# A change to a kernel

A Trainium2 kernel in raw Bass. Each change is traced through the code before it is run; then its result is given, and at the end why.

## The inputs

From the reference program:

~~~python
kernel_name = 'mk_conv_preact_d4_conv_nchw32_r4_824ed0'
~~~

The reference program's inputs, by name, type and shape:

~~~text
x: float32 [16, 32, 64, 64]
L0_conv_weights_r: float32 [4, 32, 32, 8, 16]
L0_conv_weights_i: float32 [4, 32, 32, 8, 16]
L1_conv_gain: float32 [1, 6]
L2_conv_weight: float32 [32, 32, 5, 5]
L3_conv_weights: float32 [32, 32, 64, 64]
~~~

## The kernel

This version passes the check below. Parts that the changes do not touch are left out, as marked.

~~~python
from contextlib import ExitStack
import numpy as np
import concourse.bass as bass
from concourse import mybir
F32 = mybir.dt.float32
F16 = mybir.dt.float16
I32 = mybir.dt.int32
ALU = mybir.AluOpType
ACT = mybir.ActivationFunctionType
AX = mybir.AxisListType
B, C, N = 16, 32, 64
P = 128
Q = B * C // P
IB = P // C
PIX = N * N
CH = 512
NCH = PIX // CH
ROWS = CH // N
SLOT = N // 2
# ... lines 20 to 25 left out
KX = sum(len(b) for b in L0_BLOCKS)
SLOT_AT = [[8 * (f // 2) + 2 * k + f % 2 for k in range(4)] for f in range(SLOT // 4)]
# ... lines 28 to 35 left out
def constants():
# ... lines 37 to 40 left out
    out["ident"] = np.eye(P)
    out["pair"] = np.kron(np.eye(P // 2), np.full((2, 2), 0.5))
    def two(m, k=2):
        return np.kron(np.eye(k), m)
    kt = np.arange(KT)
    fw = np.stack([np.cos(ang * np.outer(n, kt)), -np.sin(ang * np.outer(n, kt))], 1)
    out["l0_fw"] = two(fw.reshape(N, 2 * KT))
    kx = np.array(sum(L0_BLOCKS, []))
    out["l0_fh"] = complex_matrix(n, kx, -1.0)
    out["l0_ih"] = np.concatenate([complex_matrix(kx, n, 1.0) / N, np.zeros((P - 2 * KX, P))])
    iw = np.stack([np.cos(ang * np.outer(kt, n)), -np.sin(ang * np.outer(kt, n))], 1) * 2 / N
    iw[0] /= 2
    iw[0, 1] = 0
    out["l0_iw"] = two(iw.reshape(2 * KT, N), 4)
    s = np.arange(SLOT)
    fw = np.stack([np.cos(ang * np.outer(n, s)), -np.sin(ang * np.outer(n, s))], 1)
    fw[:, 1, 0] = (-1.0) ** n
    out["l3_fw"] = two(fw.reshape(N, 2 * SLOT))
    out["l3_fh"] = complex_matrix(n, n, -1.0).reshape(P, N, 2).transpose(0, 2, 1).reshape(P, P)
    out["l3_ih"] = complex_matrix(n, n, 1.0) / N
# ... lines 61 to 67 stand in the diff
        for m in range(SLOT):
            at = half * SLOT + m
            if m:
                f0[:, half, at, 0], f0[:, half, at, 1] = np.cos(ang * n * m), -np.sin(ang * n * m)
                i0[at, 0, :, half], i0[at, 1, :, half] = 2 * np.cos(ang * n * m) / N, -2 * np.sin(ang * n * m) / N
            else:
# ... lines 74 to 80 stand in the diff
    th = 2 * np.pi / PS * (np.outer(y, y) + np.outer(x, x))
    d = np.concatenate([np.cos(th), np.sin(th)], 0) / PS
    out["l1_dft"] = np.concatenate([d, d], 1)
    out["l1_same"] = np.kron(np.eye(2), np.ones((PS * PS, PS * PS)))
    ky = np.minimum(y, PS - y).astype(np.float32)
    kx8 = np.minimum(x, PS - x).astype(np.float32)
    r = np.sqrt(ky ** 2 + kx8 ** 2).astype(np.float32)
    r = np.clip(r / np.float32(np.sqrt(2.0 * (PS // 2) ** 2) + 1e-08), 0, 1).astype(f)
    centers = np.linspace(0.0, 1.0, NB)
    w = np.maximum(1.0 - np.abs(r[None] - centers[:, None]) / (1.0 / (NB - 1)), 0)
    w = w / (w.sum(0, keepdims=True) + 1e-08)
    out["l1_band"] = np.concatenate([w, w], 1)
    out["l1_high"] = np.concatenate([(r >= 0.6), (r >= 0.6)]).astype(f)[:, None]
# ... lines 94 to 97 left out
    out["l1_pick"] = np.stack([np.eye(P)[:, 16 * s:16 * s + 16] for s in range(PS)], 1).reshape(P, P)
    out["l1_spread"] = np.concatenate([np.kron(np.eye(B)[:, IB * q:IB * q + IB], np.ones((1, C)))
                                       for q in range(Q)], 1)
    out["ks_fw"] = np.tile(out["l3_fw"][0:N, 0:N].reshape(N, 2, SLOT)[:, :, sum(SLOT_AT, [])].reshape(N, N), (2, 1))
    out["ks_fh"], out["ks_fh0"] = (np.tile(out[k].reshape(N, 2, P), (2, 1, 1)) for k in ("l3_fh", "l3_fh0"))
# ... lines 103 to 110 left out
def kernel_tiles(w):
    w = w.reshape(C // IB, 2, 2, C // 2, 2, N, N)
    return w.transpose(0, 4, 6, 3, 1, 2, 5).reshape(C // IB, P, PIX)
def complex_matrix(a, b, sign):
# ... lines 115 to 117 left out
    return m.reshape(2 * len(a), 2 * len(b))
class Program:
    def __init__(self, nc, ctx, ins, out):
        self.nc, self.ins, self.out, self.names = nc, ins, out, set()
        self.ctx = ctx
        self.X = self.sb(ctx, "X", [P, Q, PIX])
        self.ident = self.sb(ctx, "ident", [P, P])
# ... lines 125 to 134 left out
        self.banks = ctx.enter_context(nc.psum_tensor("bank", [P, 8, CH], F32))
        self.psum = [self.banks[:, i] for i in range(8)]
        self.zero = self.sb(ctx, "zero", [P, 1])
        self.pace = self.sem("pace")
        self.kf = nc.dram_tensor("kf", (SLOT // 4, P, 2, C // IB, IB * N), F32, kind="Internal").ap()
        self.kf_stored = [self.sem(f"kf_stored{p}") for p in range(2)]
        self.xf = nc.dram_tensor("xf", (Q, 2, C, KT, KX * 2 * IB), F32, kind="Internal").ap()
    def sb(self, ctx, name, shape, dt=F32):
        return ctx.enter_context(self.nc.sbuf_tensor(name, shape, dt))
    def sem(self, name):
        assert name not in self.names
        self.names.add(name)
        return self.ctx.enter_context(self.nc.semaphore(name))
    def keep_warm(self, pe, n):
        for _ in range(n):
            pe.transpose(self.psum[7][:, 0:P], self.ident[:], self.ident[:])
    def chunk_stats(self, dve, q, c, step):
        dve.sem_inc(self.pace, 1)
        dve.bn_stats(self.bn[:, c, :], self.X[:, q, c * CH:(c + 1) * CH]).then_inc(step, 1)
    def group_stats(self, dve, q, step):
        at = (NCH + 2) * q
# ... lines 156 to 160 left out
        dve.scalar_tensor_tensor(self.st[:, q, 1:2], self.mv[:, 0:1], self.mv[:, 0:1], self.mv[:, 1:2],
                                 ALU.mult, ALU.add).then_inc(step, 1)
        dve.wait_ge(step, at + NCH + 2)
    def stats_stage(self, name, loads=(), copies=()):
        summed, read, deviation, done = (self.sem(f"{name}_{x}") for x in ("sum", "var", "dev", "norm"))
        gm, sm = self.gm, self.psum[0]
        const = self.sem(f"{name}_const")
        with self.nc.Block() as block:
            @block.sync
            def _(sp):
                for t, n in loads:
                    sp.dma_start(t[:], self.ins[n]).then_inc(const, 16)
                for to, of in copies:
                    sp.dma_start(to, of).then_inc(const, 16)
                if loads or copies:
                    sp.wait_ge(const, 16 * (len(loads) + len(copies)))
            @block.tensor
            def _(pe):
                pe.matmul(sm[:, 0:2 * Q], self.pair[:], self.st[:].rearrange("p q t -> p (q t)"),
                          start=True, stop=True).then_inc(summed, 1)
            @block.scalar
            def _(act):
                act.wait_ge(read, 4)
                act.activation(self.sd[:], self.var[:], ACT.Sqrt, bias=self.eps[:, 0:1]).then_inc(deviation, 1)
            @block.vector
            def _(dve):
                dve.wait_ge(summed, 1)
                dve.tensor_copy(gm[:].rearrange("p q t -> p (q t)"), sm[:, 0:2 * Q]).then_inc(read, 1)
                dve.wait_ge(read, 1)
                dve.tensor_tensor(self.var[:], gm[:, :, 0], gm[:, :, 0], ALU.mult).then_inc(read, 1)
                dve.wait_ge(read, 2)
                dve.tensor_tensor(self.var[:], gm[:, :, 1], self.var[:], ALU.subtract).then_inc(read, 1)
                dve.wait_ge(read, 3)
                dve.tensor_scalar(self.var[:], self.var[:], 0.0, None, ALU.max).then_inc(read, 1)
                dve.wait_ge(deviation, 1)
                dve.reciprocal(self.rstd[:], self.sd[:]).then_inc(done, 1)
                dve.wait_ge(done, 1)
                dve.scalar_tensor_tensor(self.shift[:], gm[:, :, 0], -1.0, self.rstd[:], ALU.mult, ALU.mult)
# ... lines 199 to 205 left out
def kernel_spectra_stage(pr, loads, filt):
    nc, ps = pr.nc, pr.psum
    tiles = C // IB
    QUADS = SLOT // 4
    const, loaded = pr.sem("ks_const"), [pr.sem(f"ks_load{p}") for p in range(2)]
    x_loaded, layer_const = pr.sem("ks_x"), pr.sem("ks_layer_const")
    turned, rows_read = pr.sem("ks_turned"), pr.sem("ks_rows_read")
    made, made_read = pr.sem("ks_made"), pr.sem("ks_made_read")
    stored, step, eps = pr.kf_stored, pr.sem("ks_step"), pr.sem("ks_eps")
    x_groups = pr.ins["x"].rearrange("(q b) c h w -> q (b c) (h w)", b=IB)
    with ExitStack() as ctx:
# ... lines 217 to 221 left out
        with nc.Block() as block:
            @block.sync
            def _(sp):
                for t, n in ((pr.ident, "ident"), (pr.pair, "pair"), (fw, "ks_fw"), (fh, "ks_fh"), (fh0, "ks_fh0")):
                    sp.dma_start(t[:], pr.ins[n]).then_inc(const, 16)
                def load(n, p):
                    sp.dma_start(src[p][:].rearrange("p c m x -> p (c m x)"), pr.ins["L3_conv_weights"][n]
                                 ).then_inc(loaded[p], 16)
                for p in range(2):
                    load(p, p)
                with sp.Fori(0, Q - 1) as i:
                    sp.dma_start(pr.X[:, i, :], x_groups[i]).then_inc(x_loaded, 16)
                    for p in range(2):
                        sp.wait_ge(turned, START + 8 * i + 4 * p + 4)
                        load(2 * i + p + 2, p)
                sp.dma_start(pr.X[:, Q - 1, :], x_groups[Q - 1]).then_inc(x_loaded, 16)
                filt.load(sp)
                for t, n in loads:
                    sp.dma_start(t[:], pr.ins[n]).then_inc(layer_const, 16)
                sp.wait_ge(layer_const, 16 * len(loads))
            @block.tensor
            def _(pe):
                def transform_rows(n, p, m, nth):
                    if m == 0:
                        pe.wait_ge(loaded[p], 16 * nth + 16)
                    for g in range(2):
# ... lines 248 to 253 left out
                        last.then_inc(turned, 1)
                def transform_columns(n, p, u):
                    if u == 0:
                        pe.wait_ge(rows_read, START + 8 * n + 8)
                    pe.wait_ge(made_read, START + 4 * n + u - 1)
                    banks = [ps[4 + 2 * (u % 2) + j] for j in range(2)]
                    def product(f, m, j, part, slots, mats):
                        half, at = slice(j * N, (j + 1) * N), SLOT * part + 4 * f
# ... lines 262 to 271 left out
                    last.then_inc(made, 1)
                def tile(n, p, nth):
                    transform_rows(n, p, 0, nth)
                    for u in (0, 1):
                        transform_columns(n - 1, 1 - p, u)
                    transform_rows(n, p, 1, nth)
                    for u in (2, 3):
                        transform_columns(n - 1, 1 - p, u)
                pe.sem_inc(turned, START)
                pe.sem_inc(made, START)
# ... lines 282 to 291 left out
            def _(dve):
# ... lines 293 to 296 left out
                with dve.Fori(0, tiles // 2) as i:
                    for p in range(2):
                        n = 2 * i + p
                        for m in range(2):
# ... lines 301 to 305 left out
                            if m == 0:
                                dve.wait_ge(made, START + 4 * n - 4)
                            for g in range(2):
                                dve.wait_ge(turned, START + 4 * n + 2 * m + g + 1)
# ... lines 310 to 316 left out
            def _(act):
                act.sem_inc(made_read, START)
                for p in range(2):
                    act.sem_inc(stored[p], START)
                with act.Fori(0, tiles // 2) as i:
                    for p in range(2):
                        n = 2 * i + p
                        act.wait_ge(stored[p], START + 32 * i)
                        for u in range(4):
                            act.wait_ge(made, START + 4 * n + u + 1)
# ... lines 327 to 329 left out
                            c.then_inc(made_read, 1)
                        act.wait_ge(made_read, START + 4 * n + 4)
                        for part in range(2):
                            act.dma_start(pr.kf[:, :, part, n, :].rearrange("s p n -> p s n"),
                                          spec[p][:, :, part].rearrange("p s o k -> p s (o k)")).then_inc(stored[p], 16)
class Forward:
    def __init__(self, pr, ctx, name, mats, slot_at, rows_by_act, norm_by_act, norm_by_dve):
        self.pr, self.slot_at = pr, slot_at
        self.norm_by_act, self.norm_by_dve = norm_by_act, norm_by_dve
        self.by = [1 if j % 2 and rows_by_act else 0 for j in range(NCH)]
        self.fw, self.fh, self.fh0 = mats
        self.turned, self.turned_read, self.high, self.made, self.kept = (
            pr.sem(f"{name}_{n}") for n in ("turned", "turned_read", "high", "made", "kept"))
        self.ready = [pr.sem(f"{name}_ready{c}") for c in range(NCH)]
        self.rows_read = [pr.sem(f"{name}_rows_read{e}") for e in range(2)]
        self.S = len(slot_at)
# ... lines 346 to 351 left out
    def wait_rows(self, pe, q, j):
        for e in range(2):
            n = self.by[:j + 1].count(e)
            if n:
                pe.wait_ge(self.rows_read[e], self.by.count(e) * q + n)
    def products(self, pe):
        ps, S, G, RW = self.pr.psum, self.S, self.G, self.RW
# ... lines 359 to 363 left out
        pe.sem_inc(self.turned, START)
        self.pr.keep_warm(pe, 7)
        with pe.Fori(0, Q) as q:
            def turn(j):
                pe.wait_ge(self.ready[j], q + 1)
                if j >= 4:
                    pe.wait_ge(self.turned_read, G * q + j - 3)
                for k in range(4):
                    at = (4 * j + k) * P
                    m = pe.transpose(ps[j % 4][:, k * P:(k + 1) * P], self.src[:, at:at + P], self.pr.ident[:])
                m.then_inc(self.turned, 1)
# ... lines 375 to 422 left out
        pr, ps, S, G = self.pr, self.pr.psum, self.S, self.G
# ... lines 424 to 461 left out
    def low_parts(self, dve):
        pr, ps, S, G = self.pr, self.pr.psum, self.S, self.G
        def normalise(q, c):
            at = slice(c * CH, (c + 1) * CH)
            dve.tensor_scalar(self.src[:, at], pr.X[:, q, at], pr.rstd[:, bass.ds(q, 1)], pr.shift[:, bass.ds(q, 1)],
                              ALU.mult, ALU.add).then_inc(self.ready[c], 1)
        def group(q, more):
# ... lines 469 to 471 left out
            for j in range(NCH):
                dve.wait_ge(self.high, G * q + j + 1)
                dve.tensor_tensor(self.tl[j % 4][:], ps[j % 4][:], self.th[j % 4][:], ALU.subtract
                                  ).then_inc(self.turned_read, 1)
# ... lines 476 to 480 left out
            for s in range(S):
                dve.wait_ge(self.high, G * q + NCH + s + 1)
                at = slice(4 * s, 4 * s + 4)
                dve.tensor_tensor(self.cl[:, :, at].rearrange("p b s c -> p s b c"),
                                  ps[s % 4][:].rearrange("p (s b c) -> p s b c", s=4, b=IB),
                                  self.ch[:, :, at].rearrange("p b s c -> p s b c"), ALU.subtract
                                  ).then_inc(self.turned_read, 1)
# ... lines 488 to 493 left out
def l0_forward_stage(pr, filt, mats, xb, wb, w_loaded, xb_loaded, y):
    nc, ps = pr.nc, pr.psum
    negated, moved = pr.sem("f0_negated"), [pr.sem(f"f0_moved{g}") for g in range(2)]
    S = KT // 4
    with ExitStack() as ctx:
# ... lines 499 to 501 left out
        xm = [pr.sb(ctx, "f0_xm", [P, 2, S, KX, 2, IB]),
              y.rearrange("p t x r b -> p (t x r b)")[:, 0:size].rearrange(
                  "p (t s x r b) -> p t s x r b", t=2, s=S, x=KX, r=2)]
        with nc.Block() as block:
# ... lines 506 to 529 left out
            def _(pe):
                filt.spread_largest(pe)
                fwd.products(pe)
            def last_group(eng, copy, blocks):
                eng.wait_ge(negated, S * Q)
# ... lines 535 to 544 left out
            def _(act):
                def keep(q, s):
                    if s == 0 and q >= 2:
                        act.wait_ge(moved[q % 2], 32 * (q // 2))
                    if s == 0 and q == 1:
                        for p in range(2):
                            act.wait_ge(pr.kf_stored[p], START + 16 * (C // IB))
                    made = ps[4 + s % 4][:, 0:IB * 2 * KX].rearrange("p (b k r) -> p k r b", b=IB, r=2)
                    act.copy(xm[q % 2][:, 0, s], made)
                    return act.copy(xm[q % 2][:, 1, s, :, 1, :], made[:, :, 0, :])
                fwd.high_parts(act, keep, False)
                last_group(act, act.copy, (0, 1))
            @block.vector
            def _(dve):
                filt.find_power(dve)
                fwd.low_parts(dve)
                last_group(dve, dve.tensor_copy, (2, 3))
            @block.gpsimd
            def _(pool):
                for q in range(Q):
                    for s in range(S):
                        pool.wait_ge(fwd.kept, START + S * q + s + 1)
                        pool.tensor_tensor(xm[q % 2][:, 1, s, :, 0, :],
                                           pr.zero[:].unsqueeze(2).broadcast_to([P, KX, IB]),
                                           xm[q % 2][:, 0, s, :, 1, :], ALU.subtract).then_inc(negated, 1)
def l0_mix_stage(pr, filt, xb, wb, w_loaded, xb_loaded, y):
    nc, ps = pr.nc, pr.psum
    mixed = pr.sem("m0_mixed")
    used = [len(b) for b in L0_BLOCKS]
    PAIR = 4 * K2
    seq = pr.sem("m0_seq")
# ... lines 576 to 580 left out
            def _(pe):
                pe.wait_ge(w_loaded, 16 * 8)
                pe.wait_ge(xb_loaded, 16 * 8 * (Q - 1))
                for t in range(KT // 4):
                    for n in range(PAIR):
                        for w in range(4):
                            m = PAIR * t + (n + PAIR // 2 * (w % 2)) % PAIR
                            kt, x = m // K2, m % K2
                            if x >= used[w]:
                                continue
                            at = slice(w % 2 * 2 * C, (w % 2 + 1) * 2 * C)
                            last = pe.matmul(ps[m // 16][w * C:(w + 1) * C, m % 16 * 2 * B:(m % 16 + 1) * 2 * B],
                                             wb[at, w // 2, :, x, kt],
                                             xb[at, w // 2, :, kt, x].rearrange("p q r b -> p r q b"),
                                             start=True, stop=True)
                    last.then_inc(mixed, 1)
# ... lines 597 to 603 left out
            def _(dve):
                filt.lay_out(dve, scaled, parts, seq)
                for p in range(2):
                    dve.wait_ge(pr.kf_stored[p], START + 16 * (C // IB))
                for t in range(KT // 4):
                    dve.wait_ge(mixed, t + 1)
                    copy_out(dve.tensor_copy, t, 2 * t)
            @block.scalar
            def _(act):
                for p in range(2):
                    act.wait_ge(pr.kf_stored[p], START + 16 * (C // IB))
                for t in range(KT // 4):
                    act.wait_ge(mixed, t + 1)
                    copy_out(act.copy, t, 2 * t + 1)
            @block.gpsimd
            def _(pool):
                for p in range(2):
                    pool.wait_ge(pr.kf_stored[p], START + 16 * (C // IB))
                pool.memset(y[:, :, KX:].rearrange("p s x r b -> p s (x r b)"), 0.0)
def inverse_stage(pr, name, y, slots, modes, mats, rows4, last):
    nc, ps = pr.nc, pr.psum
    K = P // 2 if 2 * modes <= P // 2 else P
    SG = slots // 4
# ... lines 627 to 629 left out
    staged, turned, turned_read = (pr.sem(f"{name}_{n}") for n in ("staged", "turned", "turned_read"))
    made, made_read, turned2, turned2_read = (pr.sem(f"{name}_{n}") for n in
                                              ("made", "made_read", "turned2", "turned2_read"))
    pixels, added, step, stored = (pr.sem(f"{name}_{n}") for n in ("pixels", "added", "step", "stored"))
    padded = pr.sem(f"{name}_padded")
    out_groups = pr.out.rearrange("(q b) c h w -> q (b c) (h w)", b=IB)
    with ExitStack() as ctx:
        yq = pr.sb(ctx, f"{name}_yq", [P, SG, modes, 2, IB])
        cols = pr.sb(ctx, f"{name}_cols", [P, slots, IB, C])
        rows = pr.sb(ctx, f"{name}_rows", [P, N, slots, 2])
        tt = [pr.sb(ctx, f"{name}_tt{p}", [P, CH]) for p in range(4)]
        mh, mh0, mw = mats
        with nc.Block() as block:
            @block.sync
            def _(sp):
                if last:
                    with sp.Fori(0, Q) as q:
                        for part in range(4):
                            sp.wait_ge(added, START + NCH * q + NCH // 4 * (part + 1))
                            at = slice(part * PIX // 4, (part + 1) * PIX // 4)
                            sp.dma_start(out_groups[q][:, at], pr.X[:, q, at]).then_inc(stored, 16)
                    sp.wait_ge(stored, 16 * 4 * Q)
# ... lines 652 to 656 left out
            def _(pool):
                if K < P:
                    pool.memset(cols[K:P], 0.0).then_inc(padded, 1)
                else:
                    pool.sem_inc(padded, 1)
                with pool.Fori(1, Q) as q:
                    pool.wait_ge(turned, START + SG * q)
                    for s in range(SG):
                        stage(pool, q, s)
            @block.tensor
            def _(pe):
                pe.sem_inc(turned, START)
                with pe.Fori(0, Q) as q:
                    def turn(s):
                        pe.wait_ge(staged, SG * q + s + 1)
                        if s >= 4:
                            pe.wait_ge(turned_read, SG * q + s - 3)
                        pe.sem_inc(pr.pace, 1)
                        for b in range(IB):
                            m = pe.transpose(ps[s % 4][0:K, b * P:(b + 1) * P],
                                             yq[:, s].rearrange("p k r b -> p (k r) b")[:, :, b], pr.ident[:])
                        m.then_inc(turned, 1)
# ... lines 679 to 681 left out
                    for s in range(SG):
                        if s + AHEAD < SG:
                            turn(s + AHEAD)
                        pe.wait_ge(turned_read, SG * q + s + 1)
                        if s < 4:
                            pe.wait_ge(added, START + NCH * q + s - 3)
                        else:
                            pe.wait_ge(made_read, SG * q + s - 3)
# ... lines 690 to 693 left out
                        m.then_inc(made, 1)
                    pe.wait_ge(made_read, SG * q + SG)
                    def turn_rows(g):
                        if g >= 4:
                            pe.wait_ge(turned2_read, HG * q + g - 3)
                        for k in range(4):
                            h = (4 * g + k) * rows4
                            m = pe.transpose(ps[g % 4][:, k * P:(k + 1) * P],
                                             rows[:, h:h + rows4].rearrange("p h s r -> p (h s r)"), pr.ident[:])
# ... lines 703 to 705 left out
                    for c in range(NCH):
                        g, first = c * per // 4, c * per % 4
                        if first == 0 and g + AHEAD < HG:
                            turn_rows(g + AHEAD)
                        if first == 0:
                            pe.wait_ge(turned2_read, HG * q + g + 1)
                        if c >= 4:
                            pe.wait_ge(added, START + NCH * q + c - 3)
                        for k in range(per):
                            n = rows4 * N
                            m = pe.matmul(ps[4 + c % 4][:, k * n:(k + 1) * n],
                                          tt[g % 4][:, (first + k) * P:(first + k + 1) * P], mw[:],
                                          start=True, stop=True)
                        m.then_inc(pixels, 1)
            @block.vector
            def _(dve):
                dve.sem_inc(added, START)
                for s in range(SG):
                    stage(dve, 0, s)
                with dve.Fori(0, Q) as q:
                    for c in range(NCH):
                        dve.wait_ge(pixels, NCH * q + c + 1)
                        x = pr.X[:, q, c * CH:(c + 1) * CH]
                        dve.tensor_tensor(x, x, ps[4 + c % 4][:], ALU.add).then_inc(added, 1)
                        if not last and c:
                            dve.wait_ge(added, START + NCH * q + c)
                            pr.chunk_stats(dve, q, c - 1, step)
                    if not last:
                        dve.wait_ge(added, START + NCH * q + NCH)
                        pr.chunk_stats(dve, q, NCH - 1, step)
                        pr.group_stats(dve, q, step)
            @block.scalar
            def _(act):
                with act.Fori(0, Q) as q:
                    def copy_columns(s):
                        act.wait_ge(turned, START + SG * q + s + 1)
                        act.copy(cols[0:K, 4 * s:4 * s + 4].rearrange("p s b o -> p b s o"),
                                 ps[s % 4][0:K, :].rearrange("p (b s o) -> p b s o", b=IB, s=4)
                                 ).then_inc(turned_read, 1)
                    for s in range(AHEAD):
                        copy_columns(s)
                    for s in range(SG):
                        if s + AHEAD < SG:
                            copy_columns(s + AHEAD)
                        act.wait_ge(made, SG * q + s + 1)
                        act.copy(rows[:, :, 4 * s:4 * s + 4, :].rearrange("p h s r -> p s h r"),
                                 ps[4 + s % 4][:].rearrange("p (s h r) -> p s h r", s=4, r=2)).then_inc(made_read, 1)
                    for g in range(HG):
                        act.wait_ge(turned2, HG * q + g + 1)
# ... lines 755 to 760 stand in the diff
    seq, root, picked, spread = (pr.sem(f"e1_{n}") for n in ("seq", "root", "picked", "spread"))
    zeroed, high = pr.sem("e1_zeroed"), pr.sem("e1_high")
    split = [pr.sem(f"e1_split{p}") for p in range(2)]
    HC = NCH // 2
    gained, mask, mats = (pr.sem(f"e1_{n}") for n in ("gained", "mask", "mats"))
    HALO = ROWS + 2
    with ExitStack() as ctx:
        src = pr.sb(ctx, "e1_src", [P, PIX])
        hi, lo16 = (pr.sb(ctx, f"e1_{n}", [P, Q, PIX], F16) for n in ("high_part", "low_part"))
        wide, pick, spread_m = means
        dft, same, band, high_mask = tables
        gain, mk, md = pr.sb(ctx, "e1_gain", [NB, 1]), pr.sb(ctx, "e1_mk", [P, 2]), pr.sb(ctx, "e1_md", [P, 2, P])
# ... lines 773 to 776 left out
        g1, g2 = pr.sb(ctx, "e1_g1", [P, ROWS, N]), pr.sb(ctx, "e1_g2", [P, ROWS, N])
# ... lines 778 to 781 left out
        nought = pr.sb(ctx, "e1_nought", [P, CH], F16)
        with nc.Block() as block:
            @block.sync
            def _(sp):
                sp.dma_start(gain[:], pr.ins["L1_conv_gain"].rearrange("a n -> n a")).then_inc(gained, 16)
            @block.scalar
            def _(act):
                with act.Fori(0, Q) as q:
                    for j in range(NCH):
                        act.wait_ge(split[j % 2], START + HC * (q - 1) + j // 2 + 1)
                        pr.normalise(act, src, q, j, ready)
                act.wait_ge(seq, 10)
                act.activation(g1[:], g2[:], ACT.Sqrt, bias=sq_eps[:, 0:1]).then_inc(root, 1)
            @block.tensor
            def _(pe):
# ... lines 797 to 801 left out
                with pe.Fori(0, Q // 2) as i:
                    for p in range(2):
                        q = 2 * i + p
                        pe.wait_ge(window, q + 1)
                        for s in range(NCH):
                            w = wq[p][:, 124 - B * s:124 - B * s + P]
                            pe.wait_ge(split[s % 2], START + HC * q + s // 2 + 1)
                            for part in (hi, lo16):
                                rows = part[:, q, :].rearrange("p (h w) -> p h w", w=N)
                                last = pe.matmul(ps[0][:], w, part[:, q, s * CH:(s + 1) * CH], start=False, stop=False,
                                                 skip_group_check=True)
                                if s > 0:
                                    pe.matmul(ps[1][:, 0:N], w, rows[:, ROWS * s - 1, :], start=False, stop=False,
                                              skip_group_check=True)
                                    above = wq[p][:, 124 - B * (s - 1):124 - B * (s - 1) + P]
                                    last = pe.matmul(ps[1][:, N:2 * N], above, rows[:, ROWS * s, :], start=False,
# ... lines 818 to 821 left out
                pe.wait_ge(mats, 4)
# ... lines 823 to 834 left out
            def low_part(eng, q, j):
                at = slice(j * CH, (j + 1) * CH)
                eng.wait_ge(high, NCH * q + j + 1)
                eng.tensor_tensor(lo16[:, q, at], src[:, at], hi[:, q, at], ALU.subtract).then_inc(split[j % 2], 1)
            @block.gpsimd
            def _(pool):
                pool.sem_inc(split[1], START)
                with pool.Fori(0, Q) as q:
                    for j in range(1, NCH, 2):
                        low_part(pool, q, j)
            @block.vector
            def _(dve):
                count = [0]
                def then(ins):
                    count[0] += 1
                    ins.then_inc(seq, 1)
                    dve.wait_ge(seq, count[0])
# ... lines 852 to 876 left out
                dve.tensor_scalar(mk[:, 0:1], ps[4][:, 0:1], 0.0, None, ALU.max).then_inc(mats, 1)
                then(dve.tensor_tensor(v[:], v[:], m[:, :, 2:2 + N], ALU.add))
                dve.wait_ge(mats, 1)
                dve.tensor_tensor(mk[:, 1:2], mk[:, 0:1], high_mask[:], ALU.mult).then_inc(mats, 1)
                then(dve.scalar_tensor_tensor(g1[:], d[:, 1:1 + ROWS], 2.0, d[:, 0:ROWS], ALU.mult, ALU.add))
                then(dve.tensor_tensor(g1[:], g1[:], d[:, 2:2 + ROWS], ALU.add))
                dve.wait_ge(mats, 2)
                for t in range(2):
                    dve.tensor_scalar(md[:, t, :], dft[:], mk[:, t:t + 1], None, ALU.mult).then_inc(mats, 1)
# ... lines 886 to 905 left out
def l1_filter_stage(pr, mm, edge):
    nc, ps = pr.nc, pr.psum
    ready, turned = pr.sem("p1_ready"), pr.sem("p1_turned")
    turned_read, filtered, added, scaled = (pr.sem(f"p1_{n}") for n in ("turned_read", "filtered", "added", "scaled"))
    finished, step = pr.sem("p1_finished"), pr.sem("p1_step")
    with ExitStack() as ctx:
# ... lines 912 to 914 left out
        with nc.Block() as block:
            @block.tensor
            def _(pe):
                pe.sem_inc(turned, START)
                pr.keep_warm(pe, 6)
                with pe.Fori(0, Q) as q:
                    def turn(j):
                        pe.wait_ge(ready, NCH * q + j + 1)
                        if j >= 2:
                            pe.wait_ge(turned_read, NCH * q + j - 1)
                        for k in range(4):
                            m = pe.transpose(ps[j % 2][:, k * P:(k + 1) * P],
                                             src[:, (4 * j + k) * P:(4 * j + k + 1) * P], pr.ident[:])
                        m.then_inc(turned, 1)
                    turn(0)
                    for j in range(NCH):
                        if j + 1 < NCH:
                            turn(j + 1)
                        pe.wait_ge(turned_read, NCH * q + j + 1)
                        if j == 0:
                            pe.wait_ge(added, START + NCH * q)
                        if j >= 2:
                            pe.wait_ge(added, START + NCH * q + j - 1)
# ... lines 938 to 944 left out
            def _(act):
                with act.Fori(0, Q) as q:
                    act.wait_ge(turned, START + NCH * q)
                    for j in range(3):
                        pr.normalise(act, src, q, j, ready, True)
                    for j in range(NCH):
                        act.wait_ge(turned, START + NCH * q + j + 1)
                        if j >= 2:
                            act.wait_ge(filtered, NCH * q + j - 1)
                        act.copy(tt[j % 2][:], ps[j % 2][:]).then_inc(turned_read, 1)
                        if j + 3 < NCH:
                            pr.normalise(act, src, q, j + 3, ready, True)
            @block.vector
            def _(dve):
                dve.sem_inc(added, START)
                with dve.Fori(0, Q) as q:
                    for j in range(NCH):
# ... lines 962 to 964 left out
                        two = pr.banks[:, 2 + 2 * (j % 2):4 + 2 * (j % 2)].rearrange("p h (k t n) -> p t k h n", k=4, t=2)
# ... lines 966 to 970 left out
                        dve.tensor_tensor(x, x, two[:, 0].rearrange("p k h (y x) -> p k h y x", x=PS),
                                          ALU.add).then_inc(added, 1)
# ... lines 973 to 979 left out
            def _(pool):
                with pool.Fori(0, Q) as q:
                    for j in range(NCH):
                        pool.wait_ge(scaled, NCH * q + j + 1)
                        pool.wait_ge(added, START + NCH * q + j + 1)
                        x = pr.X[:, q, j * CH:(j + 1) * CH].rearrange("p (y a x) -> p a y x", y=PS, x=PS)
                        pool.tensor_tensor(x, x, tmp[j % 2][:].rearrange("p a (y x) -> p a y x", x=PS),
                                           ALU.add).then_inc(finished, 1)
class Filter5:
    def __init__(self, pr, ctx):
        self.pr = pr
# ... lines 991 to 997 left out
        self.loaded, self.found, self.spread = (pr.sem(f"c2_{n}") for n in (
# ... lines 999 to 1014 left out
    def spread_largest(self, pe):
        bank = self.pr.psum[7]
        pe.transpose(bank[0:1, 0:P], self.largest[:], self.pr.ident[:]).then_inc(self.spread, 1)
# ... lines 1018 to 1020 left out
    def find_power(self, dve):
        bank, power = self.pr.psum[7], self.power
        dve.wait_ge(self.spread, 1)
        dve.tensor_reduce(self.top[:], bank[0:1, 0:P], AX.X, ALU.max).then_inc(self.found, 1)
# ... lines 1025 to 1052 left out
def l2_stage(pr, filt):
    nc, ps = pr.nc, pr.psum
    ready, padded, high, low = ([pr.sem(f"c2_{n}{b}") for b in range(IB)] for n in ("ready", "padded", "high", "low"))
    conv, added, step, scales = (pr.sem(f"c2_{n}") for n in ("conv", "added", "step", "scales"))
# ... lines 1057 to 1059 left out
    with ExitStack() as ctx:
        R = pr.sb(ctx, "c2_r", [P, IB, HP, HP])
        rh, rl = (pr.sb(ctx, f"c2_{n}", [P, Q, IB, HP, HP], F16) for n in ("rh", "rl"))
        nrm = pr.sb(ctx, "c2_nrm", [P, 2, Q])
        with nc.Block() as block:
# ... lines 1065 to 1071 left out
            def pad(eng, copy, q, b):
                eng.wait_ge(ready[b], 4 * q + 4)
                for p in range(4):
                    at, ry = slice(p * C, (p + 1) * C), row_parity(b, p)
                    I = R[at, b, 1 - ry:1 - ry + HN]
                    for to, of in ((slice(0, HP, HP - 1), slice(1, HP - 2, HP - 4)),) if p % 2 == 0 else (
                            (slice(HP - 2, HP - 1), slice(HP - 3, HP - 2)), (slice(HP - 1, HP), slice(1, 2))):
                        copy(I[:, :, to], I[:, :, of]).then_inc(padded[b], 1)
                eng.wait_ge(padded[b], PADS * q + 6)
                first, second = R[0:2 * C, b], R[2 * C:P, b]
                even, odd = (first, second) if b % 2 == 0 else (second, first)
                copy(even[:, 0:HP:HP - 1, :], even[:, 1:HP - 2:HP - 4, :]).then_inc(padded[b], 1)
                copy(odd[:, HP - 2, :], odd[:, HP - 3, :]).then_inc(padded[b], 1)
                copy(odd[:, HP - 1, :], odd[:, 1, :]).then_inc(padded[b], 1)
            def low_part(eng, q, b):
                eng.wait_ge(high[b], q + 1)
# ... lines 1088 to 1117 left out
            def _(pool):
                for b in range(IB):
                    pool.sem_inc(low[b], START)
                with pool.Fori(1, Q) as q:
                    for b in range(IB):
                        low_part(pool, q, b)
            @block.tensor
            def _(pe):
                pr.keep_warm(pe, 26)
                for q in range(Q):
                    for n in range(TILES // 2):
                        pair, half = n % 2, n // 2
                        pe.wait_ge(added, START + 32 * q + 8 * n - 24)
# ... lines 1131 to 1146 left out
                        for i, (kx, t) in enumerate(terms):
                            for odd in range(2):
                                for oy in range(2):
                                    first = 2 * C * ((oy + odd) % 2)
# ... lines 1151 to 1154 left out
            def _(dve):
                dve.sem_inc(added, START)
# ... lines 1157 to 1167 left out
                with dve.Fori(0, Q) as q:
                    for n in range(TILES // 2):
                        half = n // 2
                        if n == 2:
                            dve.wait_ge(added, START + 32 * q + 16)
# ... lines 1173 to 1176 left out
                        for odd, oy, ox in np.ndindex(2, 2, 2):
# ... lines 1178 to 1183 left out
                            dve.scalar_tensor_tensor(x, of.rearrange("p (y x) -> p y x", x=HN),
                                                     filt.power[at, 2:3], x, ALU.mult, ALU.add).then_inc(added, 1)
                    dve.wait_ge(added, START + 32 * q + 32)
# ... lines 1187 to 1194 left out
            def _(sp):
                load_kernel_spectra(sp, pr, kf0, 0, 0, loaded0)
            @block.tensor
            def _(pe):
                fwd.products(pe)
            @block.vector
            def _(dve):
                fwd.low_parts(dve)
            @block.scalar
            def _(act):
                fwd.high_parts(act, lambda q, s: act.copy(
                    xm[:, s, :, :, bass.ds(IB * q, IB)].rearrange("p k r b -> p b r k"),
                    pr.psum[4 + s % 4][:].rearrange("p (b r k) -> p b r k", b=IB, r=2)))
# ... lines 1208 to 1214 left out
def l3_mix_stage(pr, xm, kf0, loaded):
    nc, ps = pr.nc, pr.psum
# ... lines 1217 to 1219 left out
    staged, copied, mixed, mixed_read, fix, zeroed = (pr.sem(f"m3_{n}") for n in (
        "staged", "copied", "mixed", "mixed_read", "fix", "zeroed"))
    with ExitStack() as ctx:
# ... lines 1223 to 1234 left out
        with nc.Block() as block:
            @block.sync
            def _(sp):
                load_kernel_spectra(sp, pr, kf[1], 0, 1, loaded[1])
                with sp.Fori(1, PAIRS) as i:
                    for p in range(2):
                        sp.wait_ge(mixed, START + UNITS * i + 2 * p - 2)
                        load_kernel_spectra(sp, pr, kf[p], i, p, loaded[p])
            @block.gpsimd
            def _(pool):
                clear(pool, 0).then_inc(zeroed, 1)
# ... lines 1246 to 1273 left out
            def _(pe):
# ... lines 1275 to 1277 left out
                with pe.Fori(0, PAIRS) as i:
                    for l in range(UNITS):
                        p, half = l // 2, l % 2
# ... lines 1281 to 1295 left out
            def _(act):
# ... lines 1297 to 1301 left out
                def read(i, l):
                    act.wait_ge(mixed, START + UNITS * i + l + 1)
                    p, half = l // 2, l % 2
                    for m in range(4):
                        at = slice(p * 2 * C, (p + 1) * 2 * C)
                        k = H * half + 8 * m
                        c = act.copy(xm[at, bass.ds(2 * i, 2), k:k + 8].rearrange("p s k r b -> p k s (r b)"),
                                     ps[4 * half + m][at, :].rearrange("p (k s n) -> p k s n", s=2, n=2 * B))
# ... lines 1310 to 1325 left out
def matrices(pr, ctx, shapes, dt=F32):
    tiles = [pr.sb(ctx, f"c_{n}", shape, dt) for n, shape in shapes]
    return tiles, [(t, n) for t, (n, _) in zip(tiles, shapes)]
def four_layers(nc, ins, out, stop=None):
    with ExitStack() as ctx:
        pr = Program(nc, ctx, ins, out)
        with ExitStack() as first:
            filt = Filter5(pr, first)
            with ExitStack() as layer:
                fwd, fwd_loads = matrices(pr, layer, [("l0_fw", [P, 2, 4 * KT]), ("l0_fh", [P, 2, 2 * KX])], F16)
                inv, inv_loads = matrices(pr, layer, [("l0_ih", [P, P]), ("l0_iw", [P, 4 * N])])
                kernel_spectra_stage(pr, fwd_loads + inv_loads, filt)
                pr.stats_stage("n0")
                y = pr.sb(layer, "l0_y", [P, KT // 4, P // 4, 2, B])
                with ExitStack() as inner:
                    w_loaded, xb_loaded = pr.sem("l0_weights"), pr.sem("l0_xb_loaded")
# ... lines 1342 to 1345 left out
                inverse_stage(pr, "i0", y, KT, P // 4, (inv[0], inv[0], inv[1]), 4, False)
            if stop == 0: return dump(pr)
            with ExitStack() as layer:
                edge = pr.sb(layer, "edge", [P, Q, N])
                mm = pr.sb(layer, "mm", [P, 2, P])
                tables, table_loads = matrices(pr, layer, [("l1_dft", [P, P]), ("l1_same", [P, P]),
                                                           ("l1_band", [NB, P]), ("l1_high", [P, 1])])
                means, mean_loads = matrices(pr, layer, [("l1_mean", [P, 264]), ("l1_pick", [P, P]),
                                                         ("l1_spread", [B, Q * P])])
                pr.stats_stage("n1", mean_loads + table_loads, filt.odd_copies())
                l1_edge_stage(pr, means, tables, edge, mm)
                l1_filter_stage(pr, mm, edge)
            if stop == 1: return dump(pr)
            pr.stats_stage("n2")
            l2_stage(pr, filt)
# ... lines 1361 to 1367 stand in the diff
                fwd, fwd_loads = matrices(pr, inner, [(n, [P, 2, P]) for n in ("l3_fw16", "l3_fh16", "l3_fh016")], F16)
# ... lines 1369 to 1375 stand in the diff
        @block.sync
        def _(sp):
            og = pr.out.rearrange("(q b) c h w -> q (b c) (h w)", b=IB)
            for q in range(Q):
                sp.dma_start(og[q], pr.X[:, q, :]).then_inc(s, 16)
            sp.wait_ge(s, 64)
_INS = ["x", "L0_conv_weights_r", "L0_conv_weights_i", "L1_conv_gain", "L2_conv_weight", "L3_conv_weights"]
def kernel(**inputs):
    import concourse.bacc as bacc
    from concourse.bass_utils import run_bass_kernel_spmd
    nc = bacc.Bacc("TRN2", target_bir_lowering=False, num_devices=1)
    arrays = {n: np.ascontiguousarray(inputs[n]) for n in _INS} | constants()
    arrays["L3_conv_weights"] = np.ascontiguousarray(kernel_tiles(arrays["L3_conv_weights"]))
# ... lines 1389 to 1394 left out
~~~

## The check

Each version is built for the chip and then run in the instruction-level simulator with its race detector on. The run must end, and the outputs must be finite and agree with the reference within bounds. A version can fail by a data race, a semaphore race, a deadlock, NaN or inf, wrong values, a read of memory that it has not written, or a refusal by the build. The simulator fills memory that was never written with NaN and refuses most reads of bytes that still belong to an earlier tile. The race detector takes semaphore waits and drains, with what follows from them, as order. Queue order serves between TensorE's matmuls and transposes, except in the row-tile case below; on another engine it does not order a compute instruction's write after an earlier compute instruction's read, whatever the distance. It also counts as data races, when nothing orders them, two engines on one PSUM bank and 32-partition quadrant, reads included; two matmuls from different row tiles of one tiling mode into one bank and quadrant; and two Pool instructions in which different Q7 cores both read or both write the same 16 partitions, the cores being counted from each operand's start partition. A wait on an engine's compute instruction covers its earlier compute instructions. Most reads of SBUF or PSUM bytes last written under another tensor's name are refused, padding included.

## Change 1, to the kernel above

~~~diff
--- before.py
+++ after.py
@@ -61,7 +61,7 @@
     iw = np.stack([np.cos(ang * np.outer(s, n)), -np.sin(ang * np.outer(s, n))], 1) * 2 / N
     iw[0, 0] = 1.0 / N
     iw[0, 1] = (-1.0) ** n / N
-    out["l3_iw"] = two(iw[sum(SLOT_AT, [])].reshape(2 * SLOT, N))
+    out["l3_iw"] = np.tile(iw[sum(SLOT_AT, [])], (Q, 1, 1)).reshape(P, 2 * N)
     f0 = np.zeros((N, 2, N, 2))
     i0 = np.zeros((N, 2, N, 2))
     for half in range(2):
@@ -74,7 +74,7 @@
                 f0[:, half, at, 0], f0[:, half, at, 1] = 1.0, (-1.0) ** n
                 i0[at, 0, :, half], i0[at, 1, :, half] = 1.0 / N, (-1.0) ** n / N
     out["l3_fh0"] = f0.transpose(0, 1, 3, 2).reshape(P, P)
-    out["l3_ih0"] = i0.reshape(P, P)
+    out["l3_first"] = i0.reshape(P, P) @ np.linalg.inv(out["l3_ih"])
     k = np.arange(PS)
     y = np.repeat(k, PS)
     x = np.tile(k, PS)
@@ -755,6 +755,114 @@
                         if g >= 4:
                             act.wait_ge(pixels, NCH * q + (g - 3) * 4 // per)
                         act.copy(tt[g % 4][:], ps[g % 4][:]).then_inc(turned2_read, 1)
+def l3_inverse_stage(pr, xm, mats):
+    nc, ps = pr.nc, pr.psum
+    SG = SLOT // 4
+    turned, first, first_read, made, pixels, added, stored = (pr.sem(f"i3_{n}") for n in (
+        "turned", "first", "first_read", "made", "pixels", "added", "stored"))
+    turned_read, made_read = ([pr.sem(f"i3_{n}{e}") for e in range(2)] for n in ("turned_read", "made_read"))
+    turned_by = [a % 2 for a in range(SLOT)]
+    made_by = [1 if k % 8 in (1, 4, 7) else 0 for k in range(SLOT)]
+    out_groups = pr.out.rearrange("(q b) c h w -> q (b c) (h w)", b=IB)
+    mh, m0, mw = mats
+    with ExitStack() as ctx:
+        cols = pr.sb(ctx, "i3_cols", [P, IB, C, Q, SLOT])
+        t = xm[:].rearrange("p s k r b -> p (s k r b)").rearrange("p (r h m) -> p r h m", r=2, h=N)
+        def wait_read(eng, sems, by, n):
+            for e in range(2):
+                if e in by[:n]:
+                    eng.wait_ge(sems[e], by[:n].count(e))
+        with nc.Block() as block:
+            @block.sync
+            def _(sp):
+                for c in range(NCH):
+                    for q in range(Q):
+                        sp.wait_ge(added, Q * c + q + 1)
+                        at = slice(c * CH, (c + 1) * CH)
+                        sp.dma_start(out_groups[q][:, at], pr.X[:, q, at]).then_inc(stored, 16)
+                sp.wait_ge(stored, 16 * NCH * Q)
+            @block.tensor
+            def _(pe):
+                def turn(b):
+                    for a in range(SG * b, SG * b + SG):
+                        q, half = a % SG // 2, a % 2
+                        if a >= 4:
+                            wait_read(pe, turned_read, turned_by, a - 3)
+                        for s in range(4):
+                            m = pe.transpose(ps[a % 4][:, s * P:(s + 1) * P],
+                                             xm[:, 4 * half + s, :, :, IB * q + b].rearrange("p k r -> p (k r)"),
+                                             pr.ident[:])
+                        m.then_inc(turned, 1)
+                def first_slot(b):
+                    wait_read(pe, turned_read, turned_by, SG * b + SG)
+                    pe.matmul(ps[4 + b][:, 0:P], m0[:], cols[:, b, :, :, 0].rearrange("p o q -> p (o q)"),
+                              start=True, stop=True).then_inc(first, 1)
+                def columns(b):
+                    pe.wait_ge(first_read, b + 1)
+                    for k in range(SG * b, SG * b + SG):
+                        if k >= 4:
+                            wait_read(pe, made_read, made_by, k - 3)
+                        for o in range(4):
+                            m = pe.matmul(ps[k % 4][:, o * P:(o + 1) * P],
+                                          cols[:, b, 4 * (k - SG * b) + o].rearrange("p q s -> p (q s)"), mh[:],
+                                          start=True, stop=True)
+                        m.then_inc(made, 1)
+                turn(0)
+                for b in range(1, IB):
+                    turn(b)
+                    first_slot(b - 1)
+                columns(0)
+                first_slot(IB - 1)
+                for b in range(1, IB):
+                    columns(b)
+                wait_read(pe, made_read, made_by, SLOT)
+                for c in range(NCH):
+                    if c >= 2:
+                        pe.wait_ge(added, Q * (c - 1))
+                    for h in range(ROWS):
+                        for r in range(2):
+                            for q in range(Q):
+                                at = slice(q * SLOT, (q + 1) * SLOT)
+                                m = pe.matmul(ps[4 * (c % 2) + q][:, h * N:(h + 1) * N], t[at, r, ROWS * c + h],
+                                              mw[at, r * N:(r + 1) * N], start=r == 0, stop=r == 1)
+                    m.then_inc(pixels, 1)
+            def copy_turned(eng, copy, e, a):
+                if turned_by[a] == e:
+                    b, q, half = a // SG, a % SG // 2, a % 2
+                    eng.wait_ge(turned, a + 1)
+                    copy(cols[:, b, :, q, 16 * half:16 * half + 16].rearrange("p o (s k) -> p o s k", s=4),
+                         ps[a % 4][:].rearrange("p (s k o) -> p o s k", s=4, k=4)).then_inc(turned_read[e], 1)
+            def copy_made(eng, copy, e, k):
+                if made_by[k] == e:
+                    eng.wait_ge(made, k + 1)
+                    copy(t[:, :, :, 4 * k:4 * k + 4].rearrange("p r h o -> p h r o"),
+                         ps[k % 4][:].rearrange("p (o h r) -> p h r o", o=4, r=2)).then_inc(made_read[e], 1)
+            @block.vector
+            def _(dve):
+                def copy_first(b):
+                    dve.wait_ge(first, b + 1)
+                    dve.tensor_copy(cols[:, b, :, :, 0], ps[4 + b][:, 0:P].rearrange("p (o q) -> p o q", o=C)
+                                    ).then_inc(first_read, 1)
+                for b in range(IB):
+                    for a in range(SG * b, SG * b + SG):
+                        copy_turned(dve, dve.tensor_copy, 0, a)
+                    if b:
+                        copy_first(b - 1)
+                for k in range(SLOT):
+                    if k == 4:
+                        copy_first(IB - 1)
+                    copy_made(dve, dve.tensor_copy, 0, k)
+                for c in range(NCH):
+                    dve.wait_ge(pixels, c + 1)
+                    for q in range(Q):
+                        x = pr.X[:, q, c * CH:(c + 1) * CH]
+                        dve.tensor_tensor(x, x, ps[4 * (c % 2) + q][:], ALU.add).then_inc(added, 1)
+            @block.scalar
+            def _(act):
+                for a in range(SLOT):
+                    copy_turned(act, act.copy, 1, a)
+                for k in range(SLOT):
+                    copy_made(act, act.copy, 1, k)
 def l1_edge_stage(pr, means, tables, edge, mm):
     nc, ps = pr.nc, pr.psum
     ready, window, meant = (pr.sem(f"e1_{n}") for n in ("ready", "window", "meant"))
@@ -1361,7 +1469,7 @@
         if stop == 2: return dump(pr)
         with ExitStack() as layer:
             xm = pr.sb(layer, "xm", [P, SLOT // 4, N, 2, B])
-            inv, inv_loads = matrices(pr, layer, [("l3_ih", [P, P]), ("l3_ih0", [P, P]), ("l3_iw", [P, P])])
+            inv, inv_loads = matrices(pr, layer, [("l3_ih", [P, P]), ("l3_first", [P, P]), ("l3_iw", [P, 2 * N])])
             with ExitStack() as inner:
                 kf0 = pr.sb(inner, "m3_kf0", [P, 2, C, N])
                 loaded = [pr.sem(f"m3_load{p}") for p in range(2)]
@@ -1369,7 +1477,7 @@
                 pr.stats_stage("n3", fwd_loads + inv_loads)
                 l3_forward_stage(pr, fwd, xm, kf0, loaded[0])
                 l3_mix_stage(pr, xm, kf0, loaded)
-            inverse_stage(pr, "i3", xm, SLOT, N, inv, 2, True)
+            l3_inverse_stage(pr, xm, inv)
 def dump(pr):
     s = pr.sem("dump")
     with pr.nc.Block() as block:
~~~

### Trace

**Step 1. The diff, hunk by hunk.**
- `l3_iw`: from a block-diagonal of two to `np.tile(iw[...], (Q,1,1)).reshape(P, 2*N)`, [128,128].
- `l3_ih0` is replaced by `l3_first = i0 @ inv(l3_ih)`, [128,128].
- New `l3_inverse_stage`: SBUF tile `i3_cols` [P,4,32,4,32]; `t` is a view of `xm`; banks 0-3 for turns and columns, 4-7 for first slots, all eight for pixels. Semaphores: `turned`, `turned_read[2]`, `first`, `first_read`, `made`, `made_read[2]`, `pixels`, `added`, `stored`.
- `four_layers`: loads `l3_first` and `l3_iw` [P,2*N].
- The call `inverse_stage(pr, "i3", ...)` becomes `l3_inverse_stage(pr, xm, inv)`. The old stage's waits go with it.

**Step 2. The matrices.** `iw` is [32,2,64], and indexing by `sum(SLOT_AT, [])` keeps position 4f+k. Tiled four times it gives partition 32q+slot and column r*64+n, which is what `mw[at, r*N:(r+1)*N]` reads. The old stage formed cols.T @ ih0 for slot 0. The new one forms cols' = m0.T @ cols, then cols'.T @ ih = cols.T @ ih0 @ inv(ih) @ ih = cols.T @ ih0. `l3_ih` is a scaled inverse DFT in real form, so it is invertible and well conditioned. `SLOT_AT[0][0]` = 0, so position 0 is the packed slot. The values agree.

**Step 3. Shapes and views.** `xm` holds 8*64*2*16 = 16384 elements; with r=2 and h=64, m = 128. The transposed operand `p k r -> p (k r)` has strides 32 and 16, which merge. In `copy_turned`, (s k o) = 4*4*32 = 512 fills `cols` slots 16*half + 4s + k. `cols[:, b, :, :, 0]` has strides 128 and 32, which merge into 128 elements of step 32. The column product leaves partition 32q+s and columns (h r); `copy_made` puts it at m = 4k+o, and with k = 8b+j that is 32b + channel, the partition order of `X`. All legal.

**Step 4. Space.** `cols` takes 65536 bytes against 56 KiB for the old yq, cols, rows and tt. X, xm and cols make 192 KiB, the matrices 1.5 KiB. About 208 KiB is usable by the Trainium skill's SBUF page. The remaining persistent tiles are partly left out, but those shown are small, and `filt` was closed with `first`. No failure shows.

**Step 5. Does writing `t` over `xm` overtake the transposes?** The first write is `copy_made` k=0, after `made` >= 1. That increment is on a matmul in `columns(0)`, issued after `turn(3)`, and a wait on it covers PE's earlier reads. Ordered.

**Step 6. Turns, banks 0-3.** a=0..3 need nothing. a=4 waits for `by[:1]`: turned_read[0] >= 1. a=17 waits for `by[:14]`: 7 and 7. a=31 waits for `by[:28]`: 14 and 14, that is, reads of a=0..27. Bank a%4 was last read for a-4 <= 27. The turns are safe among themselves. After a=31, the banks hold a=28 (bank 0, read by VectorE), 29 (bank 1, ScalarE), 30 (bank 2, VectorE) and 31 (bank 3, ScalarE).

**Step 7. What stands between those reads and the next writers of banks 0-3?** After `turn(3)`, PE runs `first_slot(2)`, which waits `wait_read(..., SG * 2 + SG)` = 24: counts 12 and 12, weaker than those already met. Its output is bank 6. Next is `columns(0)`: `pe.wait_ge(first_read, b + 1)`, value 1. That is reached by `copy_first(0)`, which VectorE issues in its b=1 trip, after its copies up to a=14 and before those of a=16. It says nothing about a=28. Then k=0..3 run with no wait, because of `if k >= 4:`. k=0 writes `ps[0]`, k=1 `ps[1]`, k=2 `ps[2]`, k=3 `ps[3]`.

**Step 8. Could another line order a=28..31 before k=0..3?** The wait for all 32 reads is in `first_slot(IB - 1)`, with `SG * 3 + SG` = 32, and it stands after `columns(0)`. `copy_first(2)` follows a=30 on VectorE, but its first_read value 3 is waited for only in `columns(2)`. ScalarE's reads of a=29 and a=31 have only `turned_read[1]`, waited to 14 where 15 and 16 are needed. `made_read` waits start at k=4. Nothing orders the reads. The matmul at k=3 into bank 3 can run while ScalarE is reading turn 31 there, and k=0 into bank 0 is unordered with the VectorE read of turn 28. The PSUM page of the Trainium skill says hardware does not arbitrate two engines on one bank and quadrant, and even without overlap in time this is a write after read without a wait.

**Step 9. First slots.** `first_slot(b)` reads columns written by both engines after counts 8b+8. `copy_first` rewrites slot 0, earlier written by VectorE (half 0, even a), ordered through turned_read, PE and `first`. `columns(b)` waits for first_read b+1. Closed.

**Step 10. Deadlock.** k=7 needs `made_by[:4]`: 3 VectorE, 1 ScalarE. VectorE does k=0,2,3 before `copy_first(3)` at k==4, and PE reaches `first_slot(3)` after k=7. PE's k=8 waits for `made_by[:5]`, whose new member k=4 is ScalarE's. No cycle.

**Step 11. Pixels.** `wait_read(..., SLOT)` covers banks 0-3. Banks 4-7 are covered by first_read >= 4. For c>=2, `added` >= 4(c-1) covers chunk c-2. Row tile q always writes bank 4*(c%2)+q, so no two row tiles share a bank. Within a bank the r=0, r=1 pair closes before the next `start`. The store waits for Q*c+q+1. These hold.

**Step 12. Weighing.** Values, space and progress look sound. The one fault is banks 0-3 at the change from turns to columns: the reads of turns 28..31 are unordered with the column matmuls k=0..3. The missing order exists on every schedule, so the detector is expected to report a data race before any output is compared.

Verdict before the run: it fails with a data race (chance of passing: 4 in 100).

### Result

The version failed with a data race.

~~~text
PsumBankConflict: PSUM bank conflict (core 0): PE WRITE(bank) and the earlier DVE READ(bank) both use PSUM bank 0, partitions 0-31, and nothing orders them: the earlier instruction is DVE instruction #1089 and engine PE is only synchronized with DVE instructions through #1088.
Prior Instruction I-9870 : DVE TensorCopy wait:S[i3_turned]>=29 out=[dt.float32@i3_cols_set+12352:[[16384, 128], [128, 32], [1, 16]]] in=[dt.float32@bank_set:[[4096, 128], [1, 32], [32, 16]]]  update:S[i3_turned_read0]++1
Current Instruction I-9126 :  PE Matmult wait:S[i3_first_read]>=1 out=[dt.float32@bank_set:[[4096, 128], [1, 128]]] in=[dt.float32@c_l3_ih_set:[[128, 128], [1, 128]], dt.float32@i3_cols_set:[[16384, 128], [1, 128]]] start_tensor_calc=True stop_tensor_calc=True tile_size=(128, 128) tile_position=(0, 0) 
~~~

## Trying a fix

Steps 7 and 8 found this: the DVE instruction waiting for i3_turned >= 29 is turn 28's copy, and the PE matmul waiting for i3_first_read >= 1 is k=0. Each of k=0..3 lacks a wait for its own bank's read, of turn 28+k.

~~~diff
--- before.py
+++ after.py
@@ -803,4 +803,6 @@
                         if k >= 4:
                             wait_read(pe, made_read, made_by, k - 3)
+                        else:
+                            wait_read(pe, turned_read, turned_by, SLOT - 3 + k)
                         for o in range(4):
                             m = pe.matmul(ps[k % 4][:, o * P:(o + 1) * P],
~~~

For k=0..3 the prefix is 29 to 32 reads, so the counts are 15/14, 15/15, 16/15 and 16/16: each includes the copy of turn 28+k. Those copies wait only for turns already issued, so no cycle arises, and no space is added. Later k have made_read. The remaining risk is a fault in values or in the pixel phase that the race hid; steps 2, 9 and 11 found none there. Chance of passing: 88 in 100.

The patched version passed the check.

The pass confirms that the race between turns and columns is gone and that values, space and progress hold. The patched version was not run on a chip. The patch cures the fault: each of k=0..3 waits for just its own bank's last read, so no permitted overlap is given up and the whole change stays. Moving `first_slot(IB - 1)` before `columns(0)` would also order them, by waiting for all 32 reads; no run tested that.

## Why change 1 failed

The race detector's rule decides: PE's write to a PSUM bank and 32-partition quadrant must be ordered, by semaphore waits or drains and what follows from them, after another engine's earlier read there. In the old stage the turns used `ps[s % 4]` and the column products `ps[4 + s % 4]`, and `pe.wait_ge(turned_read, SG * q + s + 1)` stood before each product. The new stage put both on banks 0..3.

A run on a chip can be harmed: the Trainium skill's PSUM page says the hardware does not arbitrate two engines on one bank and quadrant, and the matmul may also overwrite transposed data not yet copied.

The trace in hindsight. Steps 7 and 8 decided it, and they hold. The message confirms the case of turn 28 in bank 0; the pairs for turns 29 to 31 follow from the same lines but are not reported. One sentence of step 9 is false: `first_slot(b)` does not read columns written by both engines, because position 0 lies in half 0, which only VectorE's even turns write; its wait for both engines' first 8b+8 reads is enough either way, so the step's conclusion stands. Step 4 rested on left-out persistent tiles, and step 2 on the unprinted slot-0 product of the old stage. The patched version's pass supports their conclusions of enough space and right values, since it leaves those parts alone. It also runs the order of step 10, with `copy_first(IB - 1)` at `k == 4`, to its end without a deadlock.

To carry over. When a new stage runs two loops over the same PSUM banks, check that the second loop's first trip through each bank is ordered, by its own wait or an earlier one, after the first loop's last reads there: an `if k >= 4:` guard suits only banks whose earlier reads are already ordered before the loop.
